# A change to a kernel

A Trainium2 kernel in raw Bass. Each change is traced through the code before it is run; then its result is given, and at the end why.

## The kernel

This version passes the check below. Parts that the changes do not touch are left out, as marked.

~~~python
from contextlib import ExitStack, contextmanager
import itertools
import numpy as np
import concourse.bass as bass
from concourse import mybir
def build_program(nc, t, out):
    f32, i32 = mybir.dt.float32, mybir.dt.int32
    ALU, ACT, AX = mybir.AluOpType, mybir.ActivationFunctionType, mybir.AxisListType
    ds = bass.ds
    P = 128
    N, D = t["x"].shape
    E, ED = t["edge_attr_16"].shape
    LAYERS = t["L1_gnn_W1"].shape[0]
    HEADS, DK = t["L0_gnn_rel_att"].shape[:2]
    J = 4
    CHUNK = J * P
    CHUNKS = -(-E // CHUNK)
    EP = CHUNKS * CHUNK
    WINDOWS = -(-N // P)
    NP = WINDOWS * P
    PAD_DST = NP - 1
    assert PAD_DST >= N
    STEPS = CHUNKS + WINDOWS - 1
    LAST = STEPS
# ... lines 25 to 31 stand in the diff
    COLS = D + HEADS + 1
    EPS = 1e-5
    FLOOR = -1.5e38
    CHUNK_, SLOT_, WIN_, GROUP_, END_ = (0, 255), (8, 7), (11, 63), (17, 7), (20, 1)
# ... lines 36 to 42 stand in the diff
    assert HALVES[-1][1] == GROUP
    N_ONEHOT = LAST + 2
    N_STEP = LAST + 1
    N_AGG = LAST + 1
    ctx = ExitStack()
    with ctx:
        def sb(name, shape, dt=f32):
            return ctx.enter_context(nc.sbuf_tensor(name, shape, dt))
        def pb(name, shape, dt=f32):
            return ctx.enter_context(nc.psum_tensor(name, shape, dt))
        def sem(name):
            return ctx.enter_context(nc.semaphore(name))
        def dram(name, shape, dt=f32):
            return nc.dram_tensor(name, shape, dt).ap()
# ... lines 57 to 61 left out
        tab_d = dram("node_rows", (2, NP, D))
        v_d = dram("value_rows_by_edge", (CHUNKS, P, J * D))
        score_d = dram("scores_by_edge", (EP * HEADS,))
        weight_d = dram("weights_by_edge", (EP * HEADS,))
# ... lines 66 to 71 stand in the diff
        kv_words = RING * J * 2 * D
        sums = sb("sums", [P, max(WINDOWS * AGGW, kv_words)])
# ... lines 74 to 84 stand in the diff
        dst_rows = rows[:, 0:RING * CHUNK].rearrange("p (s e) -> p s e", s=RING)
        vals = rows[:, :].rearrange("p (s j k) -> p s j k", s=RING, j=J)
        q_flat = q_res[:, :, :].rearrange("p w d -> p (w d)")
        gates = slots_of(q_flat)
        assert D == P
        SUM_, SLOTS_, COUNT_, ENDS_, ENDED_ = range(5)
        TURNS_ = LAST // UNROLL
        SUM_WORDS, ROW_WORDS = 8, 12
        away = sb("away", [P, (LAST + 4) * J])
        early = sb("early", [P, TURNS_ * (SUM_WORDS + ROW_WORDS)])
        sum_words = early[0:1, 0:TURNS_ * SUM_WORDS].bitcast(i32).rearrange("a (i n) -> a i n", n=SUM_WORDS)
        row_words = early[0:1, TURNS_ * SUM_WORDS:TURNS_ * (SUM_WORDS + ROW_WORDS)].bitcast(i32)\
            .rearrange("a (i n) -> a i n", n=ROW_WORDS)
        assert 4 * CHUNKS <= TURNS_ * (SUM_WORDS + ROW_WORDS)
        onehots = sb("onehots", [P, 4, J, P])
# ... lines 100 to 103 left out
        GROUP_WORDS = GROUP * D
        nodes = sb("nodes", [P, 3 * GROUP_WORDS])
        group_u = nodes[:, 0:GROUP_WORDS].rearrange("p (w d) -> p w d", d=D)
        group_t = nodes[:, GROUP_WORDS:2 * GROUP_WORDS]
        group_h = nodes[:, 2 * GROUP_WORDS:3 * GROUP_WORDS]
# ... lines 109 to 114 stand in the diff
        b_qkv = nodes[:, GROUP_WORDS + 2 * D:GROUP_WORDS + 5 * D].rearrange("p (a d) -> p a d", d=D)
        dst_flat = nodes[:, 2 * GROUP_WORDS:2 * GROUP_WORDS + FLAT]
        away_rows = nodes[:, 0:2 * CHUNK].rearrange("p (g e) -> p g e", g=2)
        assert 2 * CHUNK <= 2 * GROUP_WORDS
        prod = msg[:, 0, :, 0:D]
        part = sb("part", [P, 2, FH])
# ... lines 121 to 123 left out
        idx_all = sb("idx_all", [P, CHUNKS * J], i32)
# ... lines 125 to 155 left out
        cf = sb("cf", [P, 3, 2])
        wf = sb("wf", [P, 3, 2])
        div = sb("div", [P, WINDOWS])
        div_i = sb("div_i", [P, WINDOWS], i32)
        table_f = sb("table_f", [P, 3, 2])
        pos_f = sb("pos_f", [P, 3, 2])
# ... lines 162 to 167 stand in the diff
        mv = sb("mv", [P, WINDOWS, 2])
        rstd = sb("rstd", [P, WINDOWS])
# ... lines 170 to 201 left out
        ps_seg = [pb("ps_seg0", [P, 512]), pb("ps_seg1", [P, 512])]
        ps_big = [pb("ps_big0", [P, 512]), pb("ps_big1", [P, 512])]
        seg_four = ps_seg + ps_big
# ... lines 205 to 207 left out
        nothing = ps_seg[0][:, 0:1]
# ... lines 209 to 215 left out
        table_made = sem("table_made")
        table_stored = sem("table_stored")
# ... lines 218 to 220 left out
        words_loaded = sem("words_loaded")
# ... lines 222 to 258 left out
        edges_moved = sem("edges_moved")
        batches_moved = sem("batches_moved")
# ... lines 261 to 268 stand in the diff
        slot_free = sem("slot_free")
        rows_ready = sem("rows_ready")
        onehot_ready = sem("onehot_ready")
# ... lines 272 to 277 left out
        segsum_ready = sem("segsum_ready")
        agg_added = sem("agg_added")
# ... lines 280 to 282 left out
        agg_cleared = sem("agg_cleared")
# ... lines 284 to 289 left out
        node_turned = sem("node_turned")
# ... lines 291 to 293 left out
        node_mm2_ready = sem("node_mm2_ready")
        node_finished = sem("node_finished")
        group_done = sem("group_done")
        group_stored = sem("group_stored")
# ... lines 298 to 313 left out
        L1_PASS = 2
        CONV_PASS = L1_PASS + LAYERS
        LIN_PASS = CONV_PASS + 2
        GATE_TURNS = CHUNKS // UNROLL
        assert CHUNKS % UNROLL == 0 and UNROLL % 2 == 0 and GATE_TURNS < LAST // UNROLL
# ... lines 319 to 326 stand in the diff
        def one_before(value, count):
            return nc.s_assert_within(value - 1, 0, count - 2, skip_runtime_bounds_check_because="it is inside an If of value != 0")
        class Chain:
            def __init__(self, eng, semaphore, base=0):
                self.eng, self.sem, self.base, self.n = eng, semaphore, base, 0
            def __call__(self, ins, alone=False):
                ins.then_inc(self.sem, 1)
                self.n += 1
                if alone:
                    wait_alone(self.eng, "dve", self.sem, self.base + self.n)
                else:
                    self.eng.wait_ge(self.sem, self.base + self.n)
        load_no = itertools.count()
        class StepRow:
            def __init__(self, rows, at):
                self.rows, self.at = rows, at
            def get(self, field, most, step=0):
                shift, mask = field
                value = (self.rows[self.at + step] >> shift) & mask
                return nc.s_assert_within(value, 0, most, skip_runtime_bounds_check_because="the table holds no more")
            def ends(self, step):
                return (self.rows[self.at + step] >> END_[0]) != 0
        def each_step(eng, name, body, after=None, buffers=2, behind=None, turns=(0, LAST // UNROLL)):
            def load_rows(first):
                regs = [eng.alloc_register(f"{name}_row{i}_{next(load_no)}") for i in range(ROWS)]
                eng.load(regs, steps[0:1, ds(first, ROWS)])
                return [eng.snap(r, donate=True) for r in regs], regs
            def make_turn(i):
                rows_, regs = load_rows(i * UNROLL)
                for n in range(UNROLL):
                    body(i * UNROLL + (n + 1), (n + 1) % buffers, i * (UNROLL // 2) + (n + 1) // 2, StepRow(rows_, n + 1 + BEFORE))
                    if behind is not None and n + 1 in behind:
                        turn_ = StepRow(rows_, UNROLL + BEFORE)
                        with eng.If(turn_.ends(-1 - UNROLL)):
                            behind[n + 1](turn_.get(GROUP_, GROUPS - 1, -1 - UNROLL))
                if after is not None:
                    after(i * UNROLL + UNROLL, StepRow(rows_, UNROLL + BEFORE))
                for r in regs:
                    eng.free_register(r)
            begin, end = turns
            if begin == 0:
                rows_, regs = load_rows(0)
# ... lines 369 to 371 left out
            if end - begin == 1:
                make_turn(begin)
            else:
                with engine_loop(eng, begin, end) as i:
# ... lines 376 to 394 stand in the diff
            for r, value in zip(regs, words):
                eng.reg_alu(r, value, least, ALU.max)
            yield [up_to(eng.snap(r, donate=True), most) for r in regs]
            for r in regs:
                eng.free_register(r)
        def up_to(value, most):
            return nc.s_assert_within(value, 0, most, skip_runtime_bounds_check_because="the table holds no more")
# ... lines 402 to 424 left out
        def is_first(s):
            return isinstance(s, int) and s == 0
# ... lines 427 to 461 left out
        def _(sp):
# ... lines 463 to 503 left out
            sp.wait_ge(table_made, 1)
            sp.dma_start(steps_d.rearrange("(g p) -> p g", p=P), tabi[:, :]).then_inc(table_stored, 16)
            sp.wait_ge(table_stored, 16)
# ... lines 507 to 512 stand in the diff
                wait_alone(sp, "sp", qkv_kept, w + 1)
                sp.dma_start(kv_d[ds(w * P, P), :], kv_out[:, u, :]).then_inc(kv_stored[u], 16)
# ... lines 515 to 524 left out
            TURNS = CHUNKS // RING
# ... lines 526 to 528 left out
            def load_free(first, count):
                regs = [sp.alloc_register(f"free_at{i}_{next(load_no)}") for i in range(count)]
                sp.load(regs, free_at[0:1, ds(first, count)])
                return [sp.snap(r, donate=True) & 255 for r in regs], regs
            def chunk_pass(k, kind, read_sem, read_base, also=None):
                gathers = kind != "values"
                before = 0 if kind == "scores" else (k - 1) * TURNS
                gates_before = (k - L1_PASS) * TURNS
                def load_idx(turn, half):
                    sp.dma_start(idx_all[:, ds(turn * (RING * J), RING * J)].rearrange("p (c j) -> p c j", j=J),
                                 idx_by_turn[ds(turn, 1)].rearrange("g p c j -> p (g c) j")).then_inc(idx_loaded[half], 16)
                def fill(c, r):
                    if kind == "scores":
                        sp.dma_start(dst_rows[:, r, :], dst_by_chunk[ds(c, 1), 0, :].broadcast_to([P, CHUNK]))\
# ... lines 543 to 552 stand in the diff
                def spill(c, r, turn):
                    wait_alone(sp, "sp", rows_landed[r], (turn + 1) * (16 * J))
# ... lines 555 to 562 left out
                if kind in ("edges", "rows"):
                    wait_alone(sp, "sp", group_stored, (k - 1) * (16 * GROUPS))
                    wait_alone(sp, "sp", segsum_ready, N_STEP * sum_no(k))
                wait_alone(sp, "sp", read_sem, read_base)
                if kind == "scores":
                    load_idx(1, 1)
                for r in range(RING):
                    if gathers:
                        sp.sem_inc(slot_free, 1)
# ... lines 572 to 578 left out
                def make_turn(turn, half, more=True):
                    early = 0 if isinstance(turn, int) and turn == 1 else 1
                    freed, regs = load_free(turn * RING - (RING + early), RING + early)
                    for r in range(RING):
                        if kind == "scores":
                            wait_alone(sp, "sp", read_sem, freed[early + r])
                            sp.wait_ge(spilled[r], turn * 16).then_inc(slot_free, 1)
                        elif gathers:
                            sp.wait_ge(read_sem, freed[early + r] + read_base).then_inc(slot_free, 1)
                        else:
                            wait_alone(sp, "sp", read_sem, freed[early + r] + read_base)
                        fill(turn * RING + r, r)
                        if kind == "values" and r == 0 and more:
                            load_weights(turn + 1, 1 - half)
                        if kind == "scores":
                            follow(turn, r)
                            if r == 1 and early:
                                wait_alone(sp, "sp", score_added, freed[0])
                                store_scores(turn - 2)
                    if kind == "scores" and more:
                        load_idx(turn + 1, 1 - half)
                    for reg in regs:
                        sp.free_register(reg)
# ... lines 602 to 611 left out
            def load_words():
                sp.wait_ge(words_stored, 16)
                by_turn = lambda field, first, count: words_d[field:field + 1, first:first + LAST]\
# ... lines 615 to 633 left out
            sp.wait_ge(score_added, N_STEP)
# ... lines 635 to 642 left out
            sp.dma_start(away[:, :].rearrange("p (s j) -> p s j", j=J),
                         away_d[BEFORE:BEFORE + LAST + 4, :].rearrange("s (p j) -> p s j", j=J)).then_inc(away_loaded, 16)
# ... lines 645 to 647 left out
            def load_weights(turn, half):
                sp.dma_start(score[:, ds(turn * RING, RING), :], by_chunk(weight_d)[:, ds(turn * RING, RING), :])\
                    .then_inc(weights_loaded[half], 16)
# ... lines 651 to 658 left out
                    sp.dma_start(b2_row[:, n, :], one(t[name]).broadcast_to([P, D])).then_inc(layer_weights, 16)
            with sp.Fori(0, LAYERS) as l:
# ... lines 661 to 669 stand in the diff
            nc.gpsimd.memset(int_flat[:, :], PAD_DST)
            nc.gpsimd.memset(zeros[:, :], 0.0)
# ... lines 672 to 691 left out
            nc.gpsimd.affine_select(out=ident[:, :], in_=ident[:, :], compare_op=ALU.not_equal, fill=1.0,
                                    base=0, pattern=[[-1, P]], channel_multiplier=1).then_inc(consts_made, 1)
            with if_unsorted(pool, "pool"):
                pool.sem_inc(batches_moved, 1)
                with pool.Fori(0, FLAT) as i:
# ... lines 697 to 703 left out
                    pool.indirect_dma_start(attr_sorted_d, place, sort_attr, None).then_inc(edges_moved, 16)
                    wait_alone(pool, "pool", sources_moved, (i + 1) * 16)
                    wait_alone(pool, "pool", edges_moved, (i + 1) * 32)
                    pool.sem_inc(batches_moved, 1)
            def gather_pass(k, table, part_=0, gated=False):
# ... lines 709 to 718 stand in the diff
                    turn = pair * 2 + half
                    if first and r == 0:
                        pool.wait_ge(idx_loaded[half], (pair + 1) * 16)
                    wait_alone(pool, "pool", slot_free, before * RING + c + 1)
                    for j in range(J):
                        pool.indirect_dma_start(
                            target[:, r, j, :], None, table,
                            bass.IndirectOffsetOnAxis(ap=idx_all[:, c * J + j:c * J + j + 1], axis=0),
                            element_offset=part_ * (NP * D)).then_inc(rows_landed[r], 16)
                        if first:
                            if j == 0 and not (isinstance(c, int) and c < 2):
                                tell_rows((r - 2) % RING, turn if r >= 2 else turn - 1)
                        elif j == J - 2 and not is_first(c):
                            tell_rows((r - 1) % RING, turn if r >= 1 else turn - 1)
                for c in range(CHUNKS):
                    body(c, c % (2 * RING), c // (2 * RING))
                for r in range(RING - 2 if first else RING - 1, RING):
                    tell_rows(r, CHUNKS // RING - 1)
# ... lines 737 to 744 left out
            for g in range(2):
                pool.indirect_dma_start(away_rows[:, g, :], None, dst_d.rearrange("(c e) -> c e", e=CHUNK),
                                        bass.IndirectOffsetOnAxis(ap=chunk_of[:, g:g + 1], axis=0)).then_inc(away_fetched, 16)
            wait_alone(pool, "pool", weights_loaded[0], 16)
            nc.gpsimd.memset(vals[:, :, :, D + HEADS:COLS], 1.0).then_inc(ones_set, 1)
            def weigh(c, n, pair):
# ... lines 751 to 757 stand in the diff
                    out=vals[:, r, :, 0:D].rearrange("p j (h d) -> p j h d", d=DK),
                    in0=vals[:, r, :, 0:D].rearrange("p j (h d) -> p j h d", d=DK),
                    in1=score[:, ds(c, 1), :].rearrange("p c (j h a) -> p (c j) h a", h=HEADS, a=1)
                        .to_broadcast([P, J, HEADS, DK]),
                    op=ALU.mult).then_inc(weighted, 1)
# ... lines 763 to 773 stand in the diff
            pe.wait_ge(consts_made, 3)
            pe.wait_ge(order_counted, 1)
# ... lines 776 to 872 left out
            def chunk_words(flat_, slot, first, count):
                return flat_[:, ds(slot + first, count)]
# ... lines 875 to 899 left out
            with pe.Fori(0, LAYERS) as l:
# ... lines 901 to 934 left out
                def first_step(i, words):
                    with clamped(pe, words[5:6], 1, CHUNKS) as counts:
                        pe.wait_ge(rows_ready, row_base + counts[0])
# ... lines 938 to 940 left out
                def layer_steps(i, words, more):
                    told = [pe.compute_val(i * UNROLL + add_base + (n + 1)) for n in range(1, UNROLL + 1)]
                    marked = [pe.compute_val(i * UNROLL + mark_base + n) for n in range(1, UNROLL + 1)]
                    steps_to = UNROLL if more else UNROLL - 1
                    with clamped(pe, words[6:6 + steps_to], 1, CHUNKS) as counts:
                        landed = [pe.compute_val(row_base + c) for c in counts]
                    for n in range(1, UNROLL + 1):
                        u = n % 2
                        if more or n < UNROLL:
                            pe.wait_ge(rows_ready, landed[n - 1])
                            add_gates(up_to(words[n], (RING - 1) * SLOT), 1 - u, marked[n - 1])
                        else:
                            wait_alone(pe, "pe", onehot_ready, marked[n - 1])
                        sum_messages(u, told[n - 1])
                        part = {1: layer_turn, 2: layer_hidden, 3: layer_sum}.get(n)
# ... lines 956 to 958 left out
                for begin, end, more in ((0, TURNS_ - 1, True), (TURNS_ - 1, TURNS_, False)):
                    each_turn(pe, "pe", row_words, slice(0, 12), lambda i, words: layer_steps(i, words, more), (begin, end))
                for part in (layer_turn, layer_hidden, layer_sum):
                    part(GROUPS - 1)
            for i_conv in range(3):
# ... lines 964 to 969 stand in the diff
                        wait_alone(pe, "pe", node_t_ready, g * 4 + (n_conv * GROUPS * 2 + h + 2))
                        for i in range(a, b):
                            last = nc.tensor.transpose(ps_t[h][:, (i - a) * P:(i - a + 1) * P], self_u[:, i, :], ident[:, :])
                        last.then_inc(node_turned, 1)
                def conv_sum(g):
                    if i_conv < 2:
                        sum_products(n_conv, g, lambda i: [(of_window(group_t, i), w_conv[:, i_conv, :])],
                                     lambda h: wait_alone(pe, "pe", node_t_ready, g * 2 + (n_conv * GROUPS * 2 + h + 2)))
                    else:
# ... lines 979 to 1010 stand in the diff
            act.wait_ge(consts_made, 2)
            for dst, src in loads_once()[FIRST_LOADS:]:
# ... lines 1013 to 1040 left out
            act.sem_inc(gate_ready, 1)
# ... lines 1042 to 1175 left out
        def _(dve):
# ... lines 1177 to 1256 left out
            def divide(x, by, quotient, remainder):
                assert all((n * (65536 // by + 1)) >> 16 == n // by for n in range(256))
                whole_i, whole = div_i[0:x.shape[0], 0:x.shape[1]], div[0:x.shape[0], 0:x.shape[1]]
                chain(V.tensor_scalar(whole_i, x, float(65536 // by + 1), None, ALU.mult))
                chain(V.tensor_single_scalar(whole_i, whole_i, 16, ALU.arith_shift_right))
                chain(V.tensor_copy(whole, whole_i))
                if quotient is not None:
                    chain(V.tensor_copy(quotient, whole))
                chain(V.scalar_tensor_tensor(remainder, whole, -float(by), x, ALU.mult, ALU.add))
            slot_f, group_f, end_f = (table_f[:, n, :] for n in range(3))
# ... lines 1267 to 1276 left out
            V.tensor_copy(word[:, ENDED_, :], group_f).then_inc(words_made, 1)
            dve.wait_ge(words_made, 1)
            chain(V.scalar_tensor_tensor(end_f, end_f, float(1 << END_[0] - GROUP_[0]), group_f, ALU.mult, ALU.add))
            chain(V.scalar_tensor_tensor(end_f, end_f, float(1 << GROUP_[0] - WIN_[0]), wf[:, 0, :], ALU.mult, ALU.add))
# ... lines 1281 to 1286 stand in the diff
            spread = lambda a: a.rearrange("p (h a) -> p h a", a=1).to_broadcast([P, HEADS, DK])
            chain(V.tensor_tensor(by_head(w_qkv[:, 0, :]), by_head(w_qkv[:, 0, :]), spread(pri[:, :]), ALU.mult))
            chain(V.tensor_tensor(by_head(b_qkv[:, 0, :]), by_head(b_qkv[:, 0, :]), spread(pri[:, :]), ALU.mult))
# ... lines 1290 to 1319 left out
            def add_scores(count, u, c):
# ... lines 1321 to 1323 left out
                mine = score[:, ds(c, 1), :].rearrange("p c k -> p (c k)")
                V.tensor_tensor(mine, mine, part[:, u, :], ALU.add).then_inc(score_added, 1)
            def score_step(s, u, turn, row):
# ... lines 1327 to 1329 left out
                c, slot = row.get(CHUNK_, CHUNKS - 1), row.get(SLOT_, RING - 1)
# ... lines 1331 to 1399 left out
                chain(V.scalar_tensor_tensor(b_e[:, :, h], from_right, carry[:, 1, h:h + 1], b_e[:, :, h], ALU.add, ALU.max))
                V.tensor_tensor(a_e[:, :, h], score_e[:, :, h], b_e[:, :, h], ALU.subtract).then_inc(shifted, 1)
# ... lines 1402 to 1409 stand in the diff
            def sum_pass(k, start, finish, depth, halves=2):
                n_ = sum_no(k)
                base = dve.snap(n_ * N_STEP)
                wait_alone(dve, "dve", agg_cleared, n_ * GROUPS)
                dve.sem_inc(agg_added, 1)
                dve.wait_ge(segsum_ready, base)
                for n in range(depth):
                    mark_step(n * J, n)
                def end_group(g):
                    wait_alone(dve, "dve", node_mm2_ready, (n_ * GROUPS + g) * 2 + 2)
                    finish(g)
                def steps_of(i, words):
                    upto = [dve.compute_val(i * UNROLL + base + n) for n in range(UNROLL + 2)]
                    for n in range(1, UNROLL + 1):
                        mine = sums[:, ds(up_to(words[n - 1], (WINDOWS - 1) * AGGW), D)]
                        at = i * (UNROLL * J) + (n - 1 + depth) * J
                        dve.wait_ge(agg_added, upto[n])
                        dve.lower_ap(mine)
                        dve.lower_ap(away[:, ds(at, J)])
                        dve.wait_ge(segsum_ready, upto[n])
                        V.tensor_tensor(mine, mine, seg_four[(n - 1) % depth][:, 0:D], ALU.add).then_inc(agg_added, 1)
                        mark_step(at, (n - 1) % depth)
                    with dve.If(words[4] != 0), clamped(dve, words[5:6], 0, GROUPS - 1) as group:
                        end_group(group[0])
                    with dve.If(words[6] != 0), clamped(dve, words[7:8], 0, GROUPS - 1) as group:
                        g = group[0]
                        wait_alone(dve, "dve", node_turned, (n_ * GROUPS + g) * 2 + (g * (halves - 2) + 1))
# ... lines 1437 to 1442 stand in the diff
                return a[:, ds(g * GROUP + first, end - first), :]
            def summed(h, banks=ps_t):
                first, end = HALVES[h]
# ... lines 1446 to 1567 left out
            for i in range(3):
# ... lines 1569 to 1575 left out
                def finish_conv(g):
                    do = Chain(dve, group_chain[2 + i], g * OPS_CONV[i])
                    if i == 2:
                        V.tensor_tensor(of_half(x_res, g, 0), of_half(x_res, g, 0), summed(0), ALU.add)
                        V.tensor_tensor(of_half(x_res, g, 1), of_half(x_res, g, 1), summed(1), ALU.add).then_inc(node_finished, 1)
                        wait_alone(dve, "dve", node_finished, sum_no(k) * GROUPS + g + 2)
                        dve.sem_inc(group_done, 1)
                    else:
# ... lines 1584 to 1588 left out
                        dve.sem_inc(node_finished, 1)
                        do(V.tensor_tensor(grp(h_res, g), grp(h_res, g), down(b_conv[:, i, :]), ALU.add), alone=True)
                        if i == 0:
                            V.scalar_tensor_tensor(grp(h_res, g), grp(h_res, g), 0.0, across(dinv[:, ds(g * GROUP, GROUP)]),
                                                   ALU.max, ALU.mult).then_inc(group_done, 1)
                        else:
                            do(V.scalar_tensor_tensor(grp(x_res, g), grp(h_res, g), 0.0, grp(x_res, g), ALU.max, ALU.add),
                               alone=True)
# ... lines 1597 to 1603 stand in the diff
        'L2_gnn_b1', 'L2_gnn_W2', 'L2_gnn_b2', 'L3_gnn_W', 'L3_gnn_W_self']
def kernel(**inputs):
# ... lines 1606 to 1618 left out
~~~

## The check

Each version is built for the chip and then run in the instruction-level simulator with its race detector on. The run must end, and the outputs must be finite and agree with the reference within bounds. A version can fail by a data race, a semaphore race, a deadlock, NaN or inf, wrong values, a read of memory that it has not written, or a refusal by the build. The simulator fills memory that was never written with NaN and refuses most reads of bytes that still belong to an earlier tile.

## Change 1, to the kernel above

~~~diff
--- before.py
+++ after.py
@@ -25,7 +25,8 @@
     assert STEPS % 2 == 0 and CHUNKS % 4 == 0 and WINDOWS % 2 == 1
     RING = 7
     GROUP = 7
-    assert CHUNKS % RING == 0 and WINDOWS % GROUP == 0
+    WIDE = 2 * RING
+    assert CHUNKS % RING == 0 and CHUNKS % WIDE == 0 and WINDOWS % GROUP == 0
     FLAT = EP // P
     FH = J * HEADS
     AGGW = D + HEADS + 1
@@ -36,7 +37,7 @@
     UNROLL = 4
     BEFORE = 1
     ROWS = 2 * UNROLL
-    assert LAST % UNROLL == 0 and GROUP >= UNROLL
+    assert LAST % UNROLL == 0 and GROUP >= UNROLL and LAST // UNROLL % 2 == 1
     assert CHUNKS <= 255 and RING <= 7 and WINDOWS < 63 and WINDOWS // GROUP < 8
     assert LAST + ROWS <= 2 * P
     HALVES = ((0, 4), (4, 7))
@@ -66,6 +67,7 @@
         attr_sorted_d = dram("edge_attr_sorted", (EP, ED))
         gate_d = dram("gates_by_edge", (CHUNKS, P, J * D))
         words_d = dram("step_words_by_field", (5, 2 * P), i32)
+        wide_d = dram("wide_slots_by_step", (2 * P,), i32)
         away_d = dram("distances_by_step", (2 * P, CHUNK))
         x_res = sb("x_res", [P, WINDOWS, D])
         h_res = sb("h_res", [P, WINDOWS, D])
@@ -74,11 +76,16 @@
         agg = sums[:, 0:WINDOWS * AGGW].rearrange("p (w k) -> p w k", k=AGGW)
         kv_rows = sums[:, 0:kv_words].rearrange("p (s j d) -> p s j d", s=RING, j=J)
         score = sb("score", [P, CHUNKS, FH])
-        q_res = sb("q_res", [P, WINDOWS + 1, D])
+        SLOT = J * COLS
+        Q_WORDS = (WINDOWS + 1) * D
+        stock = sb("stock", [P, Q_WORDS + RING * SLOT])
+        q_res = stock[:, 0:Q_WORDS].rearrange("p (w d) -> p w d", d=D)
         scan_a = q_res[:, :, :].rearrange("p w d -> p (w d)")[:, 0:FLAT * HEADS]
         scan_b = sums[:, 0:FLAT * HEADS]
-        rows = sb("rows", [P, RING * J * COLS])
-        SLOT = J * COLS
+        rows = stock[:, Q_WORDS:Q_WORDS + RING * SLOT]
+        wide_rows = stock[:, Q_WORDS - (WIDE - RING) * SLOT:Q_WORDS + RING * SLOT]
+        wide_ring = wide_rows.rearrange("p (s k) -> p s k", s=WIDE)[:, :, 0:CHUNK].rearrange("p s (j d) -> p s j d", j=J)
+        assert (WIDE - RING) * SLOT <= Q_WORDS
         slots_of = lambda flat: flat[:, 0:RING * SLOT].rearrange("p (s k) -> p s k", s=RING)[:, :, 0:CHUNK]\
             .rearrange("p s (j d) -> p s j d", j=J)
         ring = slots_of(rows[:, :])
@@ -109,6 +116,14 @@
         score_words = score[:, :, :].rearrange("p c k -> p (c k)")
         self_u = score_words[:, 0:GROUP_WORDS].rearrange("p (w d) -> p w d", d=D)
         self_t = score_words[:, GROUP_WORDS:2 * GROUP_WORDS]
+        marks_odd = score_words[:, 2 * GROUP_WORDS:2 * GROUP_WORDS + J * CHUNK].rearrange("p (u j n) -> p u j n", u=4, j=J)
+        ROW_TURN, SUM_TURN = 12, 8
+        words_at = 2 * GROUP_WORDS + J * CHUNK
+        row_turns = score_words[0:1, words_at:words_at + TURNS_ * ROW_TURN].bitcast(i32)\
+            .rearrange("a (i n) -> a i n", n=ROW_TURN)
+        sum_turns = score_words[0:1, words_at + TURNS_ * ROW_TURN:words_at + TURNS_ * (ROW_TURN + SUM_TURN)].bitcast(i32)\
+            .rearrange("a (i n) -> a i n", n=SUM_TURN)
+        assert words_at + TURNS_ * (ROW_TURN + SUM_TURN) <= CHUNKS * FH
         node_u = nodes[:, 0:2 * D].rearrange("p (u d) -> p u d", d=D)
         node_t = nodes[:, GROUP_WORDS:GROUP_WORDS + 2 * D].rearrange("p (u d) -> p u d", d=D)
         w_qkv = nodes[:, 2 * D:5 * D].rearrange("p (a d) -> p a d", d=D)
@@ -162,6 +177,7 @@
         tabi = sb("tabi", [P, 2], i32)
         word = sb("word", [P, 5, 2], i32)
         chunk_of = sb("chunk_of", [P, 2], i32)
+        wide_of = sb("wide_of", [P, 2], i32)
         base_of = sb("base_of", [P, 2])
         steps = sb("steps", [1, 2 * P], i32)
         ones_row = sb("ones_row", [P, P])
@@ -261,8 +277,8 @@
         sort_reloaded = sem("sort_reloaded")
         idx_loaded = [sem("idx_loaded0"), sem("idx_loaded1")]
         rows_landed = [sem(f"rows_landed{r}") for r in range(RING)]
-        gates_landed = [sem(f"gates_landed{r}") for r in range(RING)]
-        values_landed = [sem(f"values_landed{r}") for r in range(RING)]
+        wide_landed = [sem(f"wide_landed{r}") for r in range(WIDE - RING)] + rows_landed
+        slot_loaded = [sem(f"slot_loaded{r}") for r in range(RING)]
         spilled = [sem(f"spilled{r}") for r in range(RING)]
         dst_row_landed = [sem(f"dst_row_landed{r}") for r in range(RING)]
         dst_row_ready = sem("dst_row_ready")
@@ -319,8 +335,10 @@
         sum_no = lambda k: k - 1
         WORD_LOADS = 11
         N_ODD = LAST + 3
-        onehot_no = lambda k, s: k * N_ONEHOT + s + (1 if isinstance(k, int) and k == 0 else N_ODD - N_ONEHOT + 1)\
-            + (2 * (k - CONV_PASS) if isinstance(k, int) and k > CONV_PASS else 0)
+        onehot_no = lambda k, s: k * N_ONEHOT + s + (1 if isinstance(k, int) and k == 0 else N_ODD - N_ONEHOT + 1)
+        conv_mark = lambda k, s: onehot_no(CONV_PASS, 0) + (k - CONV_PASS) * LAST + s
+        TURN_LOADS = 11
+        turn_no = lambda k: N_STEP * (CONV_PASS - 1) + (k - CONV_PASS) * TURNS_
         GROUPS = WINDOWS // GROUP
         def wait_alone(eng, name, semaphore, value):
             eng.wait_ge(semaphore, value).then_inc(waits_alone[name], 1)
@@ -376,19 +394,19 @@
                     make_turn(i)
         def engine_loop(eng, first, end):
             return eng.Fori(first, end)
+        def one_turn(eng, name, table, columns, i, body):
+            regs = [eng.alloc_register(f"{name}_word{n}_{next(load_no)}") for n in range(columns.stop - columns.start)]
+            eng.load(regs, table[0:1, ds(i, 1), columns].rearrange("a i n -> a (i n)"))
+            body(i, [eng.snap(r, donate=True) for r in regs])
+            for r in regs:
+                eng.free_register(r)
         def each_turn(eng, name, table, columns, body, turns=(0, LAST // UNROLL)):
-            def make_turn(i):
-                regs = [eng.alloc_register(f"{name}_word{n}_{next(load_no)}") for n in range(columns.stop - columns.start)]
-                eng.load(regs, table[0:1, ds(i, 1), columns].rearrange("a i n -> a (i n)"))
-                body(i, [eng.snap(r, donate=True) for r in regs])
-                for r in regs:
-                    eng.free_register(r)
             begin, end = turns
             if end - begin == 1:
-                make_turn(begin)
+                one_turn(eng, name, table, columns, begin, body)
             else:
                 with engine_loop(eng, begin, end) as i:
-                    make_turn(i)
+                    one_turn(eng, name, table, columns, i, body)
         @contextmanager
         def clamped(eng, words, least, most):
             regs = [eng.alloc_register(f"clamped{n}_{next(load_no)}") for n in range(len(words))]
@@ -507,6 +525,8 @@
             sp.dma_start(steps[0:1, :], steps_d.rearrange("(a s) -> a s", a=1)).then_inc(steps_loaded, 16)
             sp.wait_ge(words_made, 1)
             sp.dma_start(words_d.rearrange("f (g p) -> p f g", p=P), word[:, :, :]).then_inc(words_stored, 16)
+            sp.wait_ge(table_made, 2)
+            sp.dma_start(wide_d.rearrange("(g p) -> p g", p=P), wide_of[:, :]).then_inc(table_stored, 16)
             sp.dma_start(tab_d[1].rearrange("(p w) d -> p (w d)", p=P),
                          score[:, :, :].rearrange("p c k -> p (c k)")[:, 0:WINDOWS * D]).then_inc(table_cleared, 16)
             def store_kv(w, u, turn):
@@ -543,10 +563,10 @@
                             .then_inc(dst_row_landed[r], 16)
                     if kind == "edges":
                         sp.dma_start(gates[:, r, :, :], gate_d[ds(c, 1)].rearrange("c p (j d) -> p (c j) d", d=D))\
-                            .then_inc(gates_landed[r], 16)
+                            .then_inc(slot_loaded[r], 16)
                     if kind == "values":
                         sp.dma_start(vals[:, r, :, 0:D], v_d[ds(c, 1)].rearrange("c p (j d) -> p (c j) d", d=D))\
-                            .then_inc(values_landed[r], 16)
+                            .then_inc(slot_loaded[r], 16)
                 def tell_dst_row(r, turn):
                     wait_alone(sp, "sp", dst_row_landed[r], (turn + 1) * 16)
                     sp.sem_inc(dst_row_ready, 1)
@@ -661,9 +681,40 @@
                 k = l + L1_PASS
                 chunk_pass(k, "edges", gates_added, l * N_STEP, also=lambda: layer_loads(l))
             sp.wait_ge(gates_added, LAYERS * N_STEP)
+            sp.wait_ge(table_stored, 32)
+            by_turn = lambda field, first, turns, count: words_d[field:field + 1, first:first + turns * UNROLL]\
+                .rearrange("a (i n) -> a i n", n=UNROLL)[:, :, 0:count]
+            for to, source in (
+                (row_turns[0:1, :, 0:4], wide_d[BEFORE:BEFORE + LAST].rearrange("(a i n) -> a i n", a=1, n=UNROLL)),
+                (row_turns[0:1, :, 4:8], by_turn(COUNT_, BEFORE, TURNS_, 4)),
+                (row_turns[0:1, :, 8:9], by_turn(ENDS_, 0, TURNS_, 1)),
+                (row_turns[0:1, :, 9:10], by_turn(ENDED_, 0, TURNS_, 1)),
+                (row_turns[0:1, 1:TURNS_, 10:11], by_turn(ENDS_, 0, TURNS_ - 1, 1)),
+                (row_turns[0:1, 1:TURNS_, 11:12], by_turn(ENDED_, 0, TURNS_ - 1, 1)),
+                (sum_turns[0:1, :, 0:4], by_turn(SUM_, BEFORE, TURNS_, 4)),
+                (sum_turns[0:1, 1:TURNS_, 4:5], by_turn(ENDS_, 0, TURNS_ - 1, 1)),
+                (sum_turns[0:1, 1:TURNS_, 5:6], by_turn(ENDED_, 0, TURNS_ - 1, 1)),
+                (sum_turns[0:1, :, 6:7], by_turn(ENDS_, UNROLL, TURNS_, 1)),
+                (sum_turns[0:1, :, 7:8], by_turn(ENDED_, UNROLL, TURNS_, 1)),
+            ):
+                sp.dma_start(to, source).then_inc(words_loaded, 16)
+            def conv_slots(k):
+                begun = turn_no(k)
+                wait_alone(sp, "sp", group_stored, (k - 1) * (16 * GROUPS))
+                wait_alone(sp, "sp", segsum_ready, begun)
+                for r in range(WIDE):
+                    sp.sem_inc(slot_free, 1)
+                def free_turn(turn):
+                    freed, regs = load_free(turn * RING - WIDE, RING)
+                    for r in range(RING):
+                        sp.wait_ge(segsum_ready, ((freed[r] + (UNROLL - 1)) >> (UNROLL.bit_length() - 1)) + begun)\
+                            .then_inc(slot_free, 1)
+                    for reg in regs:
+                        sp.free_register(reg)
+                with engine_loop(sp, 2, TURNS) as turn:
+                    free_turn(turn)
             for n in range(3):
-                k = CONV_PASS + n
-                chunk_pass(k, "rows", segsum_ready, N_STEP * sum_no(k))
+                conv_slots(CONV_PASS + n)
             sp.wait_ge(out_stored, 16 * (GROUPS + 1))
         @block.gpsimd
         def _(pool):
@@ -709,10 +760,10 @@
                 first = isinstance(k, int) and k == 0
                 target = kv_rows if first else ring
                 before = 0 if first else (k - 1) * (CHUNKS // RING)
-                gates_before = (k - L1_PASS) * (CHUNKS // RING)
+                gates_before = (k - L1_PASS + 1) * (CHUNKS // RING)
                 def tell_rows(r, turn):
                     if gated:
-                        wait_alone(pool, "pool", gates_landed[r], (gates_before + turn + 1) * 16)
+                        wait_alone(pool, "pool", slot_loaded[r], (gates_before + turn + 1) * 16)
                     pool.wait_ge(rows_landed[r], (before + turn + 1) * (16 * J)).then_inc(rows_ready, 1)
                 def body(c, n, pair):
                     half, r = divmod(n, RING)
@@ -751,7 +802,7 @@
                 half, r = divmod(n, RING)
                 if r == 0:
                     wait_alone(pool, "pool", weights_loaded[half], (pair + 1) * 16)
-                wait_alone(pool, "pool", values_landed[r], (pair * 2 + half + 1) * 16)
+                wait_alone(pool, "pool", slot_loaded[r], (pair * 2 + half + 1) * 16)
                 nc.gpsimd.tensor_copy(vals[:, r, :, D:D + HEADS],
                                       score[:, ds(c, 1), :].rearrange("p c (j h) -> p (c j) h", h=HEADS))
                 nc.gpsimd.tensor_tensor(
@@ -763,11 +814,26 @@
             each_chunk(pool, 2 * RING, weigh)
             pool.wait_ge(weighted, CHUNKS)
             tables = tab_d.rearrange("t n d -> (t n) d")
+            def gather_wide(k, table, part_):
+                uses = (k - CONV_PASS) * (CHUNKS // WIDE)
+                landed_before = (0, (LAYERS + 1) * (CHUNKS // RING) * (16 * J))
+                def tell_rows(c):
+                    pool.wait_ge(wide_landed[c % WIDE], landed_before[c % WIDE // RING] + (uses + c // WIDE + 1) * (16 * J)).then_inc(rows_ready, 1)
+                for c in range(CHUNKS):
+                    wait_alone(pool, "pool", slot_free, (k - 1) * CHUNKS + c + 1)
+                    for j in range(J):
+                        pool.indirect_dma_start(
+                            wide_ring[:, c % WIDE, j, :], None, table,
+                            bass.IndirectOffsetOnAxis(ap=idx_all[:, c * J + j:c * J + j + 1], axis=0),
+                            element_offset=part_ * (NP * D)).then_inc(wide_landed[c % WIDE], 16)
+                        if j == J - 2 and c > 0:
+                            tell_rows(c - 1)
+                tell_rows(CHUNKS - 1)
             with pool.Fori(0, LAYERS // 2) as two:
                 for n in range(2):
                     gather_pass(two * 2 + (L1_PASS + n), tables, n, gated=True)
             for n in range(3):
-                gather_pass(CONV_PASS + n, tables, (LAYERS + n) % 2)
+                gather_wide(CONV_PASS + n, tables, (LAYERS + n) % 2)
         @block.tensor
         def _(pe):
             pe.sem_inc(node_turned, 1)
@@ -964,6 +1030,7 @@
                 k = CONV_PASS + i_conv
                 n_conv = sum_no(k)
                 def conv_turn(g):
+                    wait_alone(pe, "pe", node_finished, n_conv * GROUPS + g + 1)
                     turn_group(n_conv, g, 2 if i_conv < 2 else 4)
                 def conv_self(g):
                     for h, (a, b) in enumerate(HALVES):
@@ -979,32 +1046,48 @@
                         sum_products(n_conv, g, lambda i: [(of_window(group_t, i), w_conv[:, 2, :]),
                                                                     (of_window(self_t, i), w_conv[:, 3, :])],
                                      lambda h: wait_alone(pe, "pe", node_t_ready, g * 4 + (n_conv * GROUPS * 2 + h + 4)))
-                def sum_rows(slot, u, marked):
+                def sum_rows(slot, n, half, marked):
+                    marks = onehots if half == 0 else marks_odd
                     pe.wait_ge(onehot_ready, marked)
                     for j in range(J):
-                        last = nc.tensor.matmul(seg_four[u][:, 0:D], onehots[:, u, j, :], chunk_words(rows, slot, j * D, D),
-                                                start=j == 0, stop=j == J - 1)
-                    last.then_inc(segsum_ready, 1)
-                pe.wait_ge(rows_ready, n_conv * CHUNKS + 1)
-                sum_rows(0, 0, onehot_no(k, 0))
-                def conv_steps(i, words):
-                    marked = [pe.compute_val(i * UNROLL + onehot_no(k, n)) for n in range(1, UNROLL + 1)]
-                    with clamped(pe, words[5:5 + UNROLL], 1, CHUNKS) as counts:
+                        last = nc.tensor.matmul(ps_seg[half][:, n * D:n * D + D], marks[:, n, j, :],
+                                                chunk_words(wide_rows, slot, j * D, D), start=j == 0, stop=j == J - 1)
+                    if n == UNROLL - 1:
+                        last.then_inc(segsum_ready, 1)
+                def conv_steps(i, words, half):
+                    marked = [pe.compute_val(i * UNROLL + conv_mark(k, n)) for n in range(UNROLL)]
+                    with clamped(pe, words[4:4 + UNROLL], 1, CHUNKS) as counts:
                         landed = [pe.compute_val(c + n_conv * CHUNKS) for c in counts]
-                    for n in range(1, UNROLL + 1):
-                        slot = up_to(words[n - 1], (RING - 1) * SLOT)
-                        pe.wait_ge(rows_ready, landed[n - 1])
+                    for n in range(UNROLL):
+                        slot = up_to(words[n], (WIDE - 1) * SLOT)
+                        pe.wait_ge(rows_ready, landed[n])
                         for j in range(J):
-                            pe.lower_ap(chunk_words(rows, slot, j * D, D))
-                        sum_rows(slot, n % 4, marked[n - 1])
-                        part = parts.get(n)
-                        if part is not None:
+                            pe.lower_ap(chunk_words(wide_rows, slot, j * D, D))
+                        sum_rows(slot, n, half, marked[n])
+                        if i_conv == 2 and n == 1 and not is_first(i):
                             with pe.If(words[10] != 0), clamped(pe, words[11:12], 0, GROUPS - 1) as group:
-                                part(group[0])
-                parts = {1: conv_turn, 2: conv_sum} if i_conv < 2 else {1: conv_turn, 2: conv_self, 3: conv_sum}
-                each_turn(pe, "pe", row_words, slice(0, 12), conv_steps)
-                for n in sorted(parts):
-                    parts[n](GROUPS - 1)
+                                conv_self(group[0])
+                    if not is_first(i):
+                        with pe.If(words[10] != 0), clamped(pe, words[11:12], 0, GROUPS - 1) as group:
+                            conv_sum(group[0])
+                        with pe.If(words[8] != 0), clamped(pe, words[9:10], 0, GROUPS - 1) as group:
+                            conv_turn(group[0])
+                def last_parts(i, words):
+                    with pe.If(words[0] != 0), clamped(pe, words[1:2], 0, GROUPS - 1) as group:
+                        if i_conv == 2:
+                            conv_self(group[0])
+                        conv_sum(group[0])
+                if i_conv == 0:
+                    pe.wait_ge(words_loaded, 16 * (WORD_LOADS + TURN_LOADS))
+                each_turn(pe, "pe", row_turns, slice(0, 10), lambda i, words: conv_steps(0, words, 0), (0, 1))
+                with engine_loop(pe, 0, TURNS_ // 2) as two:
+                    for half in (1, 0):
+                        one_turn(pe, "pe", row_turns, slice(0, 12), two * 2 + (2 - half), lambda i, words: conv_steps(i, words, half))
+                each_turn(pe, "pe", row_turns, slice(8, 10), last_parts, (TURNS_ - 1, TURNS_))
+                conv_turn(GROUPS - 1)
+                if i_conv == 2:
+                    conv_self(GROUPS - 1)
+                conv_sum(GROUPS - 1)
         @block.scalar
         def _(act):
             act.sem_inc(node_t_ready, 1)
@@ -1281,6 +1364,8 @@
             chain(V.scalar_tensor_tensor(end_f, end_f, float(1 << WIN_[0] - SLOT_[0]), slot_f, ALU.mult, ALU.add))
             chain(V.scalar_tensor_tensor(tabi[:, :], end_f, float(1 << SLOT_[0]), cf[:, 0, :], ALU.mult, ALU.add))
             dve.sem_inc(table_made, 1)
+            divide(cf[:, 0, :], WIDE, None, slot_f)
+            V.tensor_scalar(wide_of[:, :], slot_f, float(SLOT), None, ALU.mult).then_inc(table_made, 1)
             dve.wait_ge(params_loaded, 16 * len(loads_once()))
             chain(V.tensor_scalar(pri[:, :], pri[:, :], float(DK) ** -0.5, None, ALU.mult))
             by_head = lambda a: a.rearrange("p (h d) -> p h d", d=DK)
@@ -1402,8 +1487,8 @@
             dve.wait_ge(shifted, HEADS)
             add_skip(EARLY, GROUPS)
             chain(V.tensor_copy(numbers, iota_f[:, :]))
-            def mark_step(at, u):
-                V.scalar_tensor_tensor(onehots[:, u, :, :],
+            def mark_step(at, u, marks=onehots):
+                V.scalar_tensor_tensor(marks[:, u, :, :],
                                        numbers.rearrange("p (a n) -> p a n", a=1).to_broadcast([P, J, P]), 0.0,
                                        away[:, ds(at, J)].rearrange("p (j a) -> p j a", a=1).to_broadcast([P, J, P]),
                                        ALU.add, ALU.is_equal).then_inc(onehot_ready, 1)
@@ -1437,6 +1522,53 @@
                         wait_alone(dve, "dve", agg_added, upto[UNROLL + 1])
                         start(g)
                 each_turn(dve, "dve", sum_words, slice(0, 8), steps_of)
+                end_group(GROUPS - 1)
+            def conv_pass(k, start, finish, halves):
+                n_ = sum_no(k)
+                base = n_ * N_STEP
+                wait_alone(dve, "dve", agg_cleared, n_ * GROUPS)
+                dve.sem_inc(agg_added, 1)
+                dve.wait_ge(segsum_ready, turn_no(k))
+                for n in range(2 * UNROLL):
+                    mark_step(n * J, n % UNROLL, (onehots, marks_odd)[n // UNROLL])
+                def start_group(g, added):
+                    wait_alone(dve, "dve", node_turned, (n_ * GROUPS + g) * 2 + (g * (halves - 2) + 1))
+                    wait_alone(dve, "dve", agg_added, added)
+                    start(g)
+                def end_group(g):
+                    wait_alone(dve, "dve", node_mm2_ready, (n_ * GROUPS + g) * 2 + 2)
+                    finish(g)
+                def steps_of(i, words, half, ahead=True):
+                    upto = [dve.compute_val(i * UNROLL + base + n) for n in range(1, UNROLL + 2)]
+                    dve.wait_ge(segsum_ready, dve.compute_val(i + (turn_no(k) + 1)))
+                    for n in range(UNROLL):
+                        mine = sums[:, ds(up_to(words[n], (WINDOWS - 1) * AGGW), D)]
+                        at = i * (UNROLL * J) + (n + 2 * UNROLL) * J
+                        dve.wait_ge(agg_added, upto[n])
+                        dve.lower_ap(mine)
+                        if ahead:
+                            dve.lower_ap(away[:, ds(at, J)])
+                        V.tensor_tensor(mine, mine, ps_seg[half][:, n * D:n * D + D], ALU.add).then_inc(agg_added, 1)
+                        if ahead:
+                            mark_step(at, n, (onehots, marks_odd)[half])
+                    if is_first(i):
+                        return
+                    with dve.If(words[4] != 0), clamped(dve, words[5:6], 0, GROUPS - 1) as group:
+                        end_group(group[0])
+                    with dve.If(words[6] != 0), clamped(dve, words[7:8], 0, GROUPS - 1) as group:
+                        start_group(group[0], upto[UNROLL])
+                def last_end(i, words):
+                    with dve.If(words[0] != 0), clamped(dve, words[1:2], 0, GROUPS - 1) as group:
+                        end_group(group[0])
+                if k == CONV_PASS:
+                    dve.wait_ge(words_loaded, 16 * (WORD_LOADS + TURN_LOADS))
+                one_turn(dve, "dve", sum_turns, slice(0, 4), 0, lambda i, words: steps_of(0, words, 0))
+                with engine_loop(dve, 0, TURNS_ // 2 - 1) as two:
+                    for half in (1, 0):
+                        one_turn(dve, "dve", sum_turns, slice(0, 8), two * 2 + (2 - half), lambda i, words: steps_of(i, words, half))
+                for n, half in ((TURNS_ - 2, 1), (TURNS_ - 1, 0)):
+                    one_turn(dve, "dve", sum_turns, slice(0, 8), n, lambda i, words: steps_of(i, words, half, ahead=False))
+                one_turn(dve, "dve", row_turns, slice(8, 10), TURNS_ - 1, last_end)
                 end_group(GROUPS - 1)
             def of_half(a, g, h):
                 first, end = HALVES[h]
@@ -1597,7 +1729,7 @@
                             normalise(do, x_res, g)
                             V.tensor_scalar(grp(h_res, g), group_y[:, :, :], 0.0, None, ALU.max).then_inc(group_done, 1)
                     assert do.n == OPS_CONV[i]
-                sum_pass(k, start_conv, finish_conv, 4, 2 if i < 2 else 4)
+                conv_pass(k, start_conv, finish_conv, 2 if i < 2 else 4)
 _INS = ['x', 'src', 'dst', 'edge_attr_16', 'L0_gnn_Wk', 'L0_gnn_bk', 'L0_gnn_Wq', 'L0_gnn_bq', 'L0_gnn_Wv', 'L0_gnn_bv',
         'L0_gnn_Wa', 'L0_gnn_ba', 'L0_gnn_rel_att', 'L0_gnn_rel_msg', 'L0_gnn_rel_pri', 'L0_gnn_skip', 'L1_gnn_We',
         'L1_gnn_be', 'L1_gnn_W1', 'L1_gnn_b1', 'L1_gnn_W2', 'L1_gnn_b2', 'L1_gnn_gamma', 'L1_gnn_beta', 'L2_gnn_W1',
~~~

### Trace

1. Hunks in order.
- H1/H2: `WIDE = 14`; asserts `CHUNKS % 14 == 0` and `TURNS_` odd.
- H3: DRAM `wide_d`, 256 words.
- H4: `q_res` and `rows` merge into `stock`; `wide_rows` holds 14 slots, seven in the tail of `q_res`.
- H5: `marks_odd`, `row_turns`, `sum_turns` are placed inside `score`.
- H6: tile `wide_of`.
- H7: `gates_landed` and `values_landed` become one `slot_loaded`; `wide_landed` is 7 new semaphores plus `rows_landed`.
- H8: `conv_mark`, `turn_no`, `TURN_LOADS`.
- H9: `one_turn` is split out.
- H10: SP stores `wide_of` on `table_stored`.
- H11: fills increment `slot_loaded`.
- H12: eleven word loads on `words_loaded`; `conv_slots`.
- H13/H14: Pool waits on `slot_loaded`.
- H15: `gather_wide`.
- H16/H17: PE conv passes, one `ps_seg` bank per turn, `segsum_ready` once per turn.
- H18: DVE makes `wide_of`.
- H19 to H21: `mark_step(marks)`, `conv_pass`.

2. Sizes. `slice(0, 7)` masks and the asserts limit the values: `WINDOWS` is odd, a multiple of 7, `WINDOWS // GROUP < 8`; `CHUNKS % 28 == 0`; `LAST + 8 <= 256`. The input shapes are not printed. Worked case: `WINDOWS = 49`, `CHUNKS = 196`, `LAST = 244`, `TURNS_ = 61` (odd). `FLOOR` and `COLS` aside, `FH = 4·HEADS`. With `HEADS = 8`: `score` has 6272 words, exactly `WINDOWS * D`. `words_at = 1792 + 2048 = 3840`, plus 61·20 = 5060 ≤ 6272. `SLOT = 548`, 7·548 = 3836 ≤ 6400. SBUF grows by `wide_of` only. The semaphore count is unchanged: 14 removed, 14 added.

3. `slot_loaded`. The values pass increments each slot `TURNS` times first, so layer l starts from `(l + 1)·TURNS`, which is the new `gates_before`. Can a wait for turn t be passed by the fill of turn t+1? In the layers that fill follows a `read_sem` wait that needs `rows_ready` for the slot, which follows this wait; in the values pass it needs `weighted`, which follows it too. The counts agree and one DMA per slot is in flight.

4. `table_made` and `table_stored`. DVE: `dve.sem_inc(table_made, 1)` then the `wide_of` write with `.then_inc(table_made, 1)`. SP waits 1, later 2. Can the wait for 1 be met by the second increment? The `sem_inc` is issued in the DVE stream before the chained `divide`, so it is always first. On `table_stored`, SP waits 16 before it issues the `wide_d` store, then waits 32 before reading `wide_d`. `slot_f` is overwritten after the chained reads. The `wide_of` write reads `slot_f` after the last `chain` of `divide`. No fault here.

5. Word loads into `score`. They follow `sp.wait_ge(gates_added, LAYERS * N_STEP)`. Earlier readers of `score` are the Pool `weigh` and the table clear, both long before the layers. `self_u` and `self_t` end at word 1792, below the new region. The consumers wait `16·(11 + 11) = 352` on `words_loaded`. The earlier waits for 176 sit in passes that precede `gates_added`. Unwritten words: `row_turns[0, 10:12]` and `sum_turns[0, 4:6]`. Turn 0 loads `slice(0, 10)` and `slice(0, 4)`, so neither is read. The furthest source index is 4 + 244 = 248 ≤ 256. The count-1 loads have a last dimension of one word, as the passing `by_turn` signature at `load_words` suggests; its uses are left out.

6. The `marks_odd` first write. DVE waits `agg_cleared` and `segsum_ready >= turn_no(CONV_PASS)`, equal to the old `base`. It covers words 1792 to 3840, apart from the loads. On later passes `turn_no(k)` means all `sum_rows` matmuls of the former pass are complete, so both mark sets are free.

7. `onehot_ready`. A layer pass makes `depth + LAST` marks; `N_ONEHOT = LAST + 2` fits depth 2. The old wait for step 0 was `onehot_no(k, 0)`, the first mark, so `conv_mark(CONV_PASS, 0)` is the first mark and step s waits mark s+1. The new pass makes 8 + 4·(TURNS_ − 2) = `LAST` marks, matching `(k - CONV_PASS) * LAST`. Turn 0 marks steps 8 to 11 into `onehots`, used by turn 2 with half 0. Turn 58 marks steps 240 to 243, at most `away` index 243·4 + 4, in range.

8. Steps covered. The old pass ran steps 0 to `LAST`, 245 steps; the new runs 0 to 243. `STEPS = CHUNKS + WINDOWS - 1 = 244`, so step 244 was padding beyond the real steps. Old PE: step 0 used slot 0, step n used `words[n-1]`; new step s uses `wide_d[BEFORE + s]`, which agrees with `StepRow(rows_, n + 1 + BEFORE)`. DVE adds for step s used `SUM_` words per turn in both forms. `agg_added` per pass: 1 + 244 = `N_STEP`, unchanged.

9. PSUM banks. PE turn i+2 rewrites `ps_seg[half]` columns 0 to 127 after `onehot_ready >= marked[0]`. That mark is made by DVE in turn i right after the add for n = 0: `V.tensor_tensor(... ps_seg[half][:, n*D:n*D+D] ...)` then `mark_step(at, n, ...)` inside the same n loop. So once mark n = 0 lands, PE may write the bank while DVE still has the adds n = 1, 2, 3 of turn i to read from columns 128 to 511 of that same bank. Is there another wait? PE must first finish turn i+1; that needs marks from DVE turn i−1 only, and `rows_ready`. In turn 0 and 1 all eight marks are premade, so PE runs turn 1 while DVE begins turn 0. PE turn 2, n = 0 waits `conv_mark(k, 8)` and `rows_ready`, neither of which depends on DVE adds 1 to 3. `conv_sum` and `conv_turn` waits occur only under `If`. Nothing orders the matmul against those reads. The Trainium skill, "PSUM — Partial Sum Buffer", states that two engines on one bank and quadrant at once collide even at disjoint columns, and that guarding goes by bank, not address. All 128 partitions are used by both. In the old code each step had its own bank of `seg_four`, and the mark for a bank followed its only read.

10. Byte level. Columns n of turn i+2 wait the mark issued after add n, so the same bytes are ordered as before. `start=j == 0` clears bits of the bank, but each group finishes before the next opens, and data stay. The fault in step 9 is at bank level only.

11. Slots. `conv_slots` gives 14 + (TURNS − 2)·7 = `CHUNKS` increments. Chunk c waits on `freed` of chunk c − 14, rounded up to turns; if `free_at` is the count of steps done, `(f + 3) >> 2` turns cover it. Its making is left out. `wide_landed`: slots 7 to 13 start from `(LAYERS + 1)·TURNS·64`, the scores pass plus the layers, agreeing with `before` in `gather_pass`. The gates in the `q_res` tail are last read before `gates_added`.

12. Group timing. PE runs `conv_turn` at the end of turn i on `ENDS_[4i]`; DVE starts that group in turn i−1 on `ENDS_[4 + 4(i−1)]`, the same word. PE sums in turn i+1 and DVE ends in turn i+1 on `ENDS_[4i]`. For its marks PE turn i+1 needs DVE turn i−1 only, so no cycle forms through the marks. The flag at word 244 is handled by the unconditional `GROUPS - 1` tail on both engines.

13. Weighing. Counts, initialisation and bounds close. The remaining fault is the unordered PE write and DVE read of one `ps_seg` bank, possible from turn 2 of the first conv pass and on every turn after. The forecast is a PSUM bank conflict reported by the race detector.

Verdict before the run: it fails with a data race (chance of passing: 30 in 100).

### Result

The version failed with a data race.

~~~text
PsumBankConflict: PSUM bank conflict (core 0): PE WRITE(ps_seg0) and the earlier DVE READ(ps_seg0) both use PSUM bank 0, partitions 0-31, and nothing orders them: the earlier instruction is DVE instruction #5560 and engine PE is only synchronized with DVE instructions through #5555.
Prior Instruction I-25744 : DVE TensorTensor out=[dt.float32@sums_set:R[DVE_tmp_25742][[7168, 128], [1, 128]]] in=[dt.float32@sums_set:R[DVE_tmp_25742][[7168, 128], [1, 128]], dt.float32@ps_seg0_set+384:[[512, 128], [1, 128]]] op=AluOpType.add  update:S[agg_added]++1
Current Instruction I-21700 :  PE Matmult wait:S[onehot_ready]>=R[PE_tmp_21654] out=[dt.float32@ps_seg0_set:[[512, 128], [1, 128]]] in=[dt.float32@stock_set:R[PE_tmp_21679][[10236, 128], [1, 128]], dt.float32@onehots_set:[[2048, 128], [1, 128]]] start_tensor_calc=True stop_tensor_calc=False tile_size=(128, 128) tile_position=(0, 0) 
~~~

## Trying a fix

Step 9 found this fault. DVE #5560 reads `ps_seg0_set+384`, the add of n = 3; counting alternate adds and marks back makes #5555 mark n = 0. PE I-21700 waits only for that mark, so its wait must cover the turn's fourth mark.

~~~diff
--- before.py
+++ after.py
@@ -1056,5 +1056,5 @@
                         last.then_inc(segsum_ready, 1)
                 def conv_steps(i, words, half):
-                    marked = [pe.compute_val(i * UNROLL + conv_mark(k, n)) for n in range(UNROLL)]
+                    marked = pe.compute_val(i * UNROLL + conv_mark(k, UNROLL - 1))
                     with clamped(pe, words[4:4 + UNROLL], 1, CHUNKS) as counts:
                         landed = [pe.compute_val(c + n_conv * CHUNKS) for c in counts]
@@ -1064,5 +1064,5 @@
                         for j in range(J):
                             pe.lower_ap(chunk_words(wide_rows, slot, j * D, D))
-                        sum_rows(slot, n, half, marked[n])
+                        sum_rows(slot, n, half, marked)
                         if i_conv == 2 and n == 1 and not is_first(i):
                             with pe.If(words[10] != 0), clamped(pe, words[11:12], 0, GROUPS - 1) as group:
~~~

The fourth mark of turn i+2 follows all four adds of turn i on DVE, so the first matmul comes after every read of its bank. Turns 0 and 1 wait for premade marks, which follow the former pass. The marks need only `segsum_ready` of turn i, so no cycle forms, and no count changes. The remaining risk is a hidden second fault in the group parts, whose code is partly left out. Chance of passing: 77 in 100.

The patched version passed the check.

The run confirms that the PE wait orders the bank's reads first; no chip ran the patched version. It cures the fault and gives up PE's start before the turn's fourth mark, also in turns 0 and 1. Mending `steps_of`, with marks after all adds, would by the same order also do, so "must cover the turn's fourth mark" is too strong. "The marks need only `segsum_ready`" is false: `dve.wait_ge(agg_added, upto[n])` precedes them too, and so do the waits of earlier turns on `node_mm2_ready` and `node_turned`, where their `If` is taken.

## Why change 1 failed

The rule is from the Trainium skill, "PSUM — Partial Sum Buffer": two engines on one bank and quadrant at once collide even at disjoint columns. In the passing kernel each step had its own bank of `seg_four`, and the mark followed that bank's single read. On a chip, an overlap in time would raise `PSUM_COLLISION` with wrong reads, by that page (not run).

The trace in hindsight. Step 9 decided it, by the real cause. One phrase of step 2 is false: "`slice(0, 7)` masks"; no such slice is printed, and the masks of the step fields are 255, 7, 63, 7 and 1. Step 2's sizes were a guess that the message supports: the `stock` row is 10236 = 50·128 + 7·548 words.

Steps 5 (uses of `load_words`, earlier readers of `score`), 7 (depth 2 in the layer passes) and 11 (`free_at`) rested on left-out lines. The patched version leaves those places unchanged and passed, which shows no fault there, for the simulator only. Step 5's list of earlier readers of `score` is also incomplete against the printed code: DVE's `add_scores` reads it too.

Step 12 overstates the tail: on DVE only `end_group(GROUPS - 1)` is unconditional, while the start of the group flagged at word 244 runs in the last turn under `dve.If(words[6] != 0)`. Step 13's "on every turn after" is too wide: turns 0 and 1 of the later passes wait for premade marks, which follow all adds of the former pass. The trace named no second fault.

To carry over. When a change packs several steps into column ranges of one PSUM bank, check that the signal releasing PE's first write to that bank follows every earlier access of another engine to that bank in the 32-partition quadrants that PE writes, not only the read of the same columns.
